# A change to a kernel

A Trainium2 kernel in raw Bass for eight cores. Each change is traced through the code before it is run; then its result is given, and at the end why.

## The inputs

From the reference program:

~~~python
kernel_name = 'mk_seq_postln_d1_jaxref_1024_9d717e'
def setup_inputs(seed: int = 0):
    np.random.seed(seed)
    _w = jnp.asarray
    def _L0_attn_setup():
        import jax, jax.numpy as jnp
        import numpy as np
        import math
        NUM_RFS = 1024
        DIM = 1024
        OUT_DIM = 1024
        B, S = (4, 2048)
        def _rfs(xw, ab, AB, gs):
            dot_products = jnp.einsum('...d,rd->...r', xw, ab[:, None] * gs)
            correction = (0.5 * jnp.sum(xw * xw, axis=-1))[..., None] * (ab * ab)
            return 1.0 / math.sqrt(NUM_RFS) * AB * jnp.exp(dot_products - correction)
        key = jax.random.key(seed)
        k1, k2, k3, k4 = jax.random.split(key, 4)
        x = jax.random.normal(k1, (B, S, DIM), dtype=jnp.float32) * 0.03
        input_weights = jax.random.normal(k2, (OUT_DIM, DIM), dtype=jnp.float32) * 0.03
        xis = jax.random.uniform(k3, (NUM_RFS,), dtype=jnp.float32) * 0.5
        proj_matrix = jax.random.normal(k4, (NUM_RFS, DIM), dtype=jnp.float32)
        return {'x': x, 'input_weights': input_weights, 'xis': xis, 'proj_matrix': proj_matrix}
    _L0_attn_in = _L0_attn_setup()
    def _L0_ffn_setup():
        import jax, jax.numpy as jnp
        import numpy as np
        DIM = 1024
        HIDDEN = 3072
        SCALE = 1.0 / 127.0
        def _dequant(w_int, dtype):
            return w_int.astype(dtype) * jnp.asarray(SCALE, dtype)
        key = jax.random.key(seed)
        k_x, k_g, k_u, k_d = jax.random.split(key, 4)
        x = jax.random.normal(k_x, (4, 2048, DIM), dtype=jnp.float32)
        w_gate = jax.random.randint(k_g, (HIDDEN, DIM), -127, 128, dtype=jnp.int32)
        w_up = jax.random.randint(k_u, (HIDDEN, DIM), -127, 128, dtype=jnp.int32)
        w_down = jax.random.randint(k_d, (DIM, HIDDEN), -127, 128, dtype=jnp.int32)
        return {'x': x, 'w_gate': w_gate, 'w_up': w_up, 'w_down': w_down}
    _L0_ffn_in = _L0_ffn_setup()
    _d = {
        "L0_attn_x": _L0_attn_in["x"],
        "L0_attn_input_weights": _L0_attn_in["input_weights"],
        "L0_attn_xis": _L0_attn_in["xis"],
        "L0_attn_proj_matrix": _L0_attn_in["proj_matrix"],
        "L0_ffn_w_gate": _L0_ffn_in["w_gate"],
        "L0_ffn_w_up": _L0_ffn_in["w_up"],
        "L0_ffn_w_down": _L0_ffn_in["w_down"],
    }
    _x0 = _d["L0_attn_x"]
    _d["L0_attn_x"] = jax.random.normal(jax.random.fold_in(jax.random.key(seed), 1), (2, 8192, 1024), dtype=_x0.dtype)
    del _x0
    return _d
~~~

## The kernel

This version passes the check below. Parts that the changes do not touch are left out, as marked.

~~~python
import math
import numpy as np
import ml_dtypes
import concourse.bass as bass
import concourse.mybir as mybir
from concourse.bass_utils import run_bass_kernel_spmd
F32 = mybir.dt.float32
BF16 = mybir.dt.bfloat16
I8 = mybir.dt.int8
AF = mybir.ActivationFunctionType
OP = mybir.AluOpType
NCORES = 8
D = 1024
H = 3072
T = 2048
TILE = 512
NT = T // TILE
NM = T // 128
DK = D // 128
RC = D // 128
HC = H // 128
HP = HC // 2
LN32 = math.log(32.0)
KB = 1024
SLOT = 7 * 1024
SBUF0 = 16512
A_BLOCK = {1: 4, 2: 5, 3: 0, 4: 1, 5: 6, 6: 3, 7: 2}
B_BLOCK = {1: 4, 2: 0, 3: 2, 4: 3, 5: 1, 6: 6, 7: 5}
SUM_OF = {6: (0, 2, OP.add), 4: (0, 1, OP.add), 5: (3, 1, OP.add),
          3: (3, 0, OP.subtract), 2: (2, 1, OP.subtract)}
SUMS = (6, 4, 5, 3, 2)
BEHIND = {3: 5, 2: 6}
def places(keys):
    return {k: n + 1 for n, k in enumerate(keys)}
FEAT_PARTS = [
    (0, (0, 1, 2, 3), (0, 1, 2, 3)), (0, (4, 5), (4, 5)),
    (1, (0, 1, 2, 3), (6, 7, 0, 1)), (1, (4, 5), (2, 3)),
    (0, (6, 7), (4, 5)), (1, (6, 7), (6, 7)),
    (2, (0, 1, 2, 3), (0, 1, 2, 3)), (2, (4, 5, 6, 7), (4, 5, 6, 7)),
    (3, (0, 1, 2, 3), (0, 1, 2, 3)),
]
FEAT_END = (3, (4, 5, 6, 7), (4, 5, 6, 7))
FEAT = places([(t, rc) for t, rcs, _ in FEAT_PARTS for rc in rcs] + [("w", rc) for rc in range(RC)]
              + [(FEAT_END[0], rc) for rc in FEAT_END[1]])
IDLE = {0: 8, 2: 2, 4: 4, 6: 9}
ON_ACT = range(7, NM - 1)
X_TODO = {8: (0, 5, 3), 9: (0, 4, 6), 10: (0, 2), 11: (1, 5, 3), 12: (1, 4, 6), 13: (1, 2)}
X_DVE = places([(0, X_TODO[i][0], o) for i in X_TODO for o in X_TODO[i][1:]] + [(1, 1, o) for o in (5, 3, 4)])
X_POOL = places([(1, 0, o) for o in (5, 3, 4, 6, 2)] + [(1, 1, o) for o in (6, 2)])
ORDER = list(range(1, HP)) + [0]
UNITS = [(0, 0), (1, 0), (0, 1), (1, 1)] + [(n, pr) for n in range(2, HP) for pr in range(2)]
END = len(UNITS) - 1
GATE_PE = places((4, 5, 1, 6, 2, 3, 7))
GATE_DVE = {0: places(("e1", "e2", "w1", "w2", "w3", "e3")),
            1: {k: 6 + v for k, v in places(("e1", "e2", "w1", "h21", "w2", "w3", "h12", "e3")).items()}}
GATE_ACT = {0: places(("c4", "g21", "g12", "g22", "g11")), 1: {"c4": 6}}
STAGES = 12
SEQ = (4, 5, 1, 3, 7, 2, 6)
S_SUMS = places([(0, 6), (0, 4), (0, 2), (0, 5), (0, 3), (1, 6), (1, 4), (1, 2), (1, 5), (1, 3)])
ADDS = places([(pr, k, m, z) for pr in range(2) for k in SEQ for m in range(4)
               for z in {4: (21,), 5: (12, 11), 1: (11,), 3: (12,), 7: (11,), 2: (21,), 6: (22,)}[k]])
POOLS = places([(pr, k, m, j) for pr in range(2) for k in SEQ for m in range(4)
                for j in range({5: 1, 1: 3, 3: 1, 2: 1}.get(k, 0))])
SQUARES = places([(pr, k, m) for pr in range(2) for k in (3, 7, 2, 6) for m in range(4)])
NORMS = places([(pr, row, m) for pr in range(2) for row in range(2) for m in range(4)])
def build_nc():
    nc = bass.Bass("TRN2", target_bir_lowering=False)
    xfm_h = nc.dram_tensor("xfm", [128, NT * 4096], F32, kind="ExternalInput")
    xtok_h = nc.dram_tensor("xtok", [T, D], F32, kind="ExternalInput")
    projT_h = nc.dram_tensor("projT", [128, 8192], F32, kind="ExternalInput")
    iwT_h = nc.dram_tensor("iwT", [128, 8192], F32, kind="ExternalInput")
    wgu_h = nc.dram_tensor("wgu", [128, HC * 2048], I8, kind="ExternalInput")
    wd_h = nc.dram_tensor("wd", [128, HC * 1024], I8, kind="ExternalInput")
    t_hbm = nc.dram_tensor("t_hbm", [128, 7, 6144], BF16, kind="Internal")
    x1_hbm = nc.dram_tensor("x1_hbm", [T, D], BF16, kind="Internal")
    xisc_h = nc.dram_tensor("xisc", [128, DK], F32, kind="ExternalInput")
    out_h = nc.dram_tensor("out", [T, D], F32, kind="ExternalOutput")
    def at(name, kb, cols, dt):
        return nc.alloc_sbuf_tensor_at(name, [128, cols], dt, offset=SBUF0 + int(kb * KB))
    mhalf = at("mhalf", 0.5, 128, BF16)
    xisc = at("xisc_sb", 1, DK, F32)
    biasx = at("biasx", 1.0625, DK, F32)
    lnst = at("lnst", 1.125, 8 * 8, F32)
    lnst2 = at("lnst2", 1.375, 8 * 16, F32)
    spare = at("spare", 1.875, DK, F32)
    proj = at("proj", 2, 8192, BF16)
    iw = at("iw", 18, 8192, BF16)
    xf = at("xf", 34, NT * 4096, BF16)
    wt = at("wt", 66, 8192, BF16)
    raw = at("raw", 82, 2 * 1024, F32)
    fe = at("fe", 82, NT * 4096, BF16)
# ... lines 92 to 108 left out
    zd = at("zd", 2, 8 * 1024, F32)
    tbuf = [at(f"tbuf{i}", kb, 6144, BF16) for i, kb in enumerate((154, 34, 178))]
    sbuf = [at(f"sbuf{i}", kb, 6144, BF16) for i, kb in enumerate((46, 166))]
    xres = at("xres", 190, 8 * 1024, BF16)
    junk2 = at("junk2", 206, 512, BF16)
    P = nc.alloc_psum_tensor("P", [128, 8 * 512], F32)
    sem = nc.alloc_semaphore
    raw_in = [sem(f"raw_in{i}") for i in range(2)]
    xis_in = sem("xis_in")
    xf_in = {(t, k): sem(f"xf_in{t}{k}") for t in range(NT) for k in range(4) if (t, k) != (0, 0)}
    pj_in = {(g, k): sem(f"pj_in{g}{k}") for g in range(2) for k in range(4) if (g, k) != (0, 0)}
    iw_in = [sem(f"iw_in{k}") for k in range(4)]
    stage_in = [sem(f"stage_in{b}") for b in range(2)]
    stage_out = [sem(f"stage_out{s}") for s in range(5)]
    ring_in = [sem(f"ring_in{s}") for s in range(2)]
    xt_in = [sem(f"xt_in{s}") for s in range(4)]
    x1_out = [sem(f"x1_out{s}") for s in range(4)]
    x1_turn = [sem(f"x1_turn{s}") for s in range(4)]
    t_in = [sem(f"t_in{b}") for b in range(3)]
    xr_in = {(row, m): sem(f"xr_in{row}{m}") for row in range(2) for m in range(4)}
    z_out = {(row, m): sem(f"z_out{row}{m}") for row in range(2) for m in range(4)}
    end_out = [sem(f"end_out{c}") for c in range(2)]
    mm_feat, mm_sx, mm_sw, mm_attn, mm_gate, mm_down = [
        sem(n) for n in ("mm_feat", "mm_sx", "mm_sw", "mm_attn", "mm_gate", "mm_down")]
    v_init, v_x0, v_bias, v_sq, v_arg, v_z, v_stat, v_x1, v_xsum, v_gate, v_ssum, v_add, v_var, v_apply = [
        sem(n) for n in ("v_init", "v_x0", "v_bias", "v_sq", "v_arg", "v_z", "v_stat", "v_x1", "v_xsum",
                         "v_gate", "v_ssum", "v_add", "v_var", "v_apply")]
    a_pj0, a_sx, a_sqw, a_sw, a_exp, a_root, a_x1, a_gate, a_sqz, a_rstd = [
        sem(n) for n in ("a_pj0", "a_sx", "a_sqw", "a_sw", "a_exp", "a_root", "a_x1", "a_gate", "a_sqz", "a_rstd")]
    g_stage, g_ring, g_xsum, g_mult, g_add = [sem(n) for n in ("g_stage", "g_ring", "g_xsum", "g_mult", "g_add")]
    def bank(b, n=1):
        return P[:, b * 512:(b + n) * 512]
    def x1_done(i):
        if i in ON_ACT:
            return a_x1, 2 * (i - ON_ACT[0] + 1)
        return v_x1, (i if i < ON_ACT[0] else ON_ACT[0]) + 1
    def x1_turned(i):
        return x1_turn[i % 4], 16 * (i // 4 + 1)
    def x1_stored(i):
        return x1_out[i % 4], 16 * (i // 4 + 1)
    def x_block(pr, i):
        if i < 4:
            row, col = ((0, 0), (1, 1), (0, 1), (1, 0))[i]
            o = (2 * pr + col) * 4096 + row * 2048
            return x1t[:, o:o + 2048]
        o = (pr * 3 + i - 4) * 2048
        return xsum[:, o:o + 2048]
    def x_half(pr, h, i):
        return x_block(pr, i).rearrange("p (dk n) -> p dk n", dk=4)[:, :, h * 256:(h + 1) * 256]
    def x_half_tokens(pr, h):
        return [8 * pr + 4 * t + 2 * h + m for t in range(2) for m in range(2)]
    def x_sum(e, pr, h, o):
        i, j, op = SUM_OF[o]
        return e.tensor_tensor(x_half(pr, h, o), x_half(pr, h, i), x_half(pr, h, j), op)
    def x_summed(pr, h, o):
        return (v_xsum, X_DVE[pr, h, o]) if (pr, h, o) in X_DVE else (g_xsum, X_POOL[pr, h, o])
    def stage_buf(s):
        return s % 2 if s < 4 else 0
    def stage_loaded(s):
        return stage_in[stage_buf(s)], 16 * ((s // 2 + 1) if s < 4 else s - 1)
    def stage_stored(s):
        return (stage_out[s], 16) if s < 4 else (stage_out[4], 16 * (s - 3))
    def stage_store(e, s):
        b = stage[stage_buf(s)]
        return e.dma_start(t_hbm[:, :, s * 512:(s + 1) * 512],
                           b[:, :].rearrange("p (k n) -> p k n", k=7)).then_inc(stage_stored(s)[0], 16)
    def ring_block(s, i, lo=0, hi=1024):
        return ring[:, s * SLOT + i * 1024 + lo:s * SLOT + i * 1024 + hi]
    def ring_loaded(n):
        return ring_in[n % 2], 16 * (n // 2 + 1)
    def ring_summed(n, w, o):
        return 10 * n + 5 * w + SUMS.index(o) + 1
    def hslot(s, half, tile):
        o = s * 4096 + half * 2048 + tile * 512
        return hact[:, o:o + 512]
    def gate_pe(u, w, k):
        return 14 * u + 7 * w + GATE_PE[k]
    def gate_dve(u, w, what):
        return 14 * u + GATE_DVE[w][what]
    def gate_act(u, w, what):
        return 6 * u + GATE_ACT[w][what]
    def gate_bufs(u, w):
        par = w * 2 + u % 2
        return ebuf[:, par * 512:(par + 1) * 512], wbuf[:, par * 512:(par + 1) * 512]
    def gate_slots(u):
        n, pr = UNITS[u]
        return {(i, j): hslot(ORDER[n], i, 2 * pr + j) for i in range(2) for j in range(2)}
    def h_block(pr, i):
        row, col = ((0, 0), (1, 1), (0, 1), (1, 0))[i]
        return hact[:, :].rearrange("p (s h t n) -> p s h t n", s=HP, h=2, t=4)[:, :, col, 2 * pr + row, :]
    S_BUF = {6: 0, 4: 1, 5: 0}
    def s_view(pr, o):
        if o < 4:
            return h_block(pr, o)
        return sbuf[S_BUF[o]][:, :].rearrange("p (s n) -> p s n", s=HP)
    def zrow(pr, row, m):
        if pr == 0:
            o = m * 2048 + row * 1024
            return zd[:, o:o + 1024].rearrange("p (c n) -> p c n", c=2)
        seg = zh[:, :].rearrange("p (s g n) -> p s g n", s=HP, g=4)
        if row == 0:
            return seg[:, 4 + 2 * m:6 + 2 * m, 2, :]
        o = m * 2048 + 1024
        return zh[:, o:o + 2 * 1024 - 512].rearrange("p (c n) -> p c n", c=3)[:, 0:3:2, :]
    def zq(pr, row, col, m):
        return zrow(pr, row, m)[:, col, :]
    def xr(row, m):
        o = row * 4096 + m * 1024
        return xres[:, o:o + 1024]
    def lcol(row, m, j):
        c = 16 * (4 * row + m) + j
        return lnst2[:, c:c + 1]
    def down_pe(i, m):
        return 4 * i + m + 1
    def applied(pr, row, m):
        return NORMS[pr, row, m]
    def sync_program(e):
# ... lines 226 to 228 left out
        def load_xt(i):
            e.dma_start(xtok[:, (i % 4) * 1024:(i % 4 + 1) * 1024],
                        xtok_h[i * 128:(i + 1) * 128, :]).then_inc(xt_in[i % 4], 16)
        def x1_away(i):
            t, m = divmod(i, 4)
            o = (i % 4) * 1024
            dst = x1t[:, t * 4096:(t + 1) * 4096].rearrange("p (dk n) -> p dk n", dk=DK)[:, :, m * 128:(m + 1) * 128]
            e.wait_ge(*x1_done(i))
            e.dma_start_transpose(dst, x1k[:, o:o + 1024]).then_inc(x1_turn[i % 4], 16)
            e.dma_start(x1_hbm[i * 128:(i + 1) * 128, :], x1k[:, o:o + 1024]).then_inc(x1_out[i % 4], 16)
# ... lines 239 to 241 left out
        for i in range(NM):
# ... lines 243 to 245 left out
            if i == 1:
                e.wait_ge(mm_feat, len(FEAT))
            if 0 < i <= ON_ACT[0]:
                x1_away(i - 1)
# ... lines 250 to 255 left out
        def load_xr(pr, row, m):
            i = 8 * pr + 4 * row + m
            e.dma_start(xr(row, m), x1_hbm[i * 128:(i + 1) * 128, :]).then_inc(xr_in[row, m], 16)
        def load_t(i):
            e.dma_start(tbuf[i % 3][:, :], t_hbm[:, B_BLOCK[SEQ[i % 7]], :]).then_inc(t_in[i % 3], 16)
# ... lines 261 to 277 left out
        def store(pr, row, m):
            i = 8 * pr + 4 * row + m
            e.wait_ge(v_apply, applied(pr, row, m))
            e.dma_start(out_h[i * 128:(i + 1) * 128, :].rearrange("p (c n) -> p c n", c=2),
                        zrow(pr, row, m)).then_inc(z_out[row, m], 16)
        for i in range(14):
            pr, k = i // 7, SEQ[i % 7]
            if i + 3 < 14:
                if k in (7, 6):
                    for m in range(2):
                        store(pr, 0 if k == 7 else 1, m)
                e.wait_ge(mm_down, down_pe(i, 3))
                load_t(i + 3)
                if k in (7, 6):
# ... lines 292 to 296 left out
            if (pr, k) == (0, 3):
                for m in range(4):
                    e.wait_ge(g_add, POOLS[0, 1, m, 2])
                    load_xr(1, 1, m)
                    load_xr(1, 0, m)
        for m in range(3):
            store(1, 1, m)
        i = NM - 1
        e.wait_ge(v_apply, applied(1, 1, 3))
        e.dma_start(out_h[i * 128:(i + 1) * 128, 0:512], zq(1, 1, 0, 3)).then_inc(end_out[0], 16)
        for row in range(2):
            for m in range(4):
                e.wait_ge(z_out[row, m], 16 if (row, m) == (1, 3) else 32)
        for c in range(2):
            e.wait_ge(end_out[c], 16)
    def gpsimd_program(e):
        def load_x(t, k):
            o = t * 4096 + k * 1024
            e.dma_start(xf[:, o:o + 1024], xfm_h[:, o:o + 1024]).then_inc(xf_in[t, k], 16)
        def load_pj(g, k):
            o = g * 4096 + k * 1024
            e.dma_start(proj[:, o:o + 1024], projT_h[:, o:o + 1024]).then_inc(pj_in[g, k], 16)
# ... lines 319 to 332 left out
        def stage_load(s):
            b = stage_buf(s)
            e.dma_start(stage[b][:, 0:2048], wd_h[:, s * 2048:(s + 1) * 2048]).then_inc(stage_in[b], 16)
        def stage_sums(s):
            b = stage[stage_buf(s)]
            e.wait_ge(*stage_loaded(s))
            for o in SUMS:
                i, j, op = SUM_OF[o]
                if o in BEHIND:
                    e.wait_ge(g_stage, 5 * s + SUMS.index(BEHIND[o]) + 1)
                e.tensor_tensor(b[:, o * 512:(o + 1) * 512], b[:, i * 512:(i + 1) * 512],
                                b[:, j * 512:(j + 1) * 512], op).then_inc(g_stage, 1)
        def load_ring(n):
            s = n % 2
            e.dma_start(ring[:, s * SLOT:s * SLOT + 4096],
                        wgu_h[:, ORDER[n] * 4096:(ORDER[n] + 1) * 4096]).then_inc(ring_in[s], 16)
        def ring_sums(n, w):
            if w == 0:
                e.wait_ge(*ring_loaded(n))
            for o in SUMS:
                i, j, op = SUM_OF[o]
                if o in BEHIND:
                    e.wait_ge(g_ring, ring_summed(n, w, BEHIND[o]))
                e.tensor_tensor(*(ring_block(n % 2, x, w * 512, w * 512 + 512) for x in (o, i, j)),
                                op).then_inc(g_ring, 1)
# ... lines 358 to 383 left out
        for u, (n, pr) in enumerate(UNITS):
# ... lines 385 to 387 left out
            e.wait_ge(v_gate, gate_dve(u, 1, "w3"))
            e.tensor_tensor(h[1, 1], wb, h[1, 1], OP.mult).then_inc(g_mult, 1)
            e.wait_ge(v_gate, gate_dve(u, 1, "e3"))
            e.tensor_tensor(h[0, 0], eb, h[0, 0], OP.mult).then_inc(g_mult, 1)
            if pr == 0:
                continue
# ... lines 394 to 404 left out
        def add(pr, k, m, j, out, a, c, op):
            return e.tensor_tensor(out, a, c, op).then_inc(g_add, 1)
        for i in range(14):
            pr, k = i // 7, SEQ[i % 7]
            for m in range(4):
                z11, z12, z21, z22 = [zq(pr, r, c, m) for r in range(2) for c in range(2)]
                x0, x1 = xr(0, m), xr(1, m)
                if k == 5:
                    e.wait_ge(xr_in[0, m], 16 * (pr + 1))
                    e.wait_ge(xr_in[1, m], 16 * (pr + 1))
                    if pr:
                        e.wait_ge(mm_down, down_pe(6, 3))
                        e.wait_ge(v_ssum, S_SUMS[0, 3])
                    else:
                        e.wait_ge(mm_gate, gate_pe(END, 1, 7))
                    add(pr, k, m, 0, z22, x1[:, 512:1024], x0[:, 512:1024], OP.subtract)
                elif k == 1:
                    e.wait_ge(v_add, ADDS[pr, 1, m, 11])
                    e.wait_ge(g_add, POOLS[pr, 5, m, 0])
                    add(pr, k, m, 0, z22, z22, z11, OP.add)
                    e.wait_ge(g_add, POOLS[pr, 1, m, 0])
                    add(pr, k, m, 1, z11, z11, x0[:, 0:512], OP.add)
                    e.wait_ge(g_add, POOLS[pr, 1, m, 1])
                    add(pr, k, m, 2, z11, z11, x1[:, 0:512], OP.subtract)
                elif k == 3:
                    e.wait_ge(v_add, ADDS[pr, 3, m, 12])
                    e.wait_ge(g_add, POOLS[pr, 1, m, 2])
                    add(pr, k, m, 0, z22, z22, z12, OP.add)
                elif k == 2:
                    e.wait_ge(v_add, ADDS[pr, 2, m, 21])
                    e.wait_ge(g_add, POOLS[pr, 3, m, 0])
                    add(pr, k, m, 0, z22, z22, z21, OP.subtract)
    def vector_program(e):
# ... lines 438 to 444 left out
        def norm_x(t):
# ... lines 446 to 448 left out
            for k in range(2):
# ... lines 450 to 455 left out
                x = xf[:, t * 4096 + a:t * 4096 + b]
                e.tensor_tensor(sqx[:, o + a:o + b], x, x, OP.mult).then_inc(v_sq, 1)
                c = o + a
                e.wait_ge(v_sq, 5 * t + 2 * k + 1)
# ... lines 460 to 464 left out
        def feat_args(t, rcs, banks):
            e.wait_ge(a_sx, t + 1)
            o = (t % 2) * 512
            for rc, b in zip(rcs, banks):
                n = FEAT[t, rc]
                s = (n - 1) % 2
                e.wait_ge(mm_feat, n)
                if n > 2:
                    e.wait_ge(a_exp, n - 2)
                e.scalar_tensor_tensor(arg[:, s * 1024:s * 1024 + 512], sbc[:, o:o + 512], xisc[:, rc:rc + 1],
                                       bank(b), OP.mult, OP.add).then_inc(v_arg, 1)
        norm_x(0)
        feat_args(*FEAT_PARTS[0])
# ... lines 478 to 484 left out
        for part in FEAT_PARTS[6:]:
            feat_args(*part)
        e.wait_ge(a_sw, 1)
        for rc in range(RC):
            n = FEAT["w", rc]
            s = (n - 1) % 2
            e.wait_ge(mm_feat, n)
            e.wait_ge(a_exp, n - 2)
            e.scalar_tensor_tensor(arg[:, s * 1024:(s + 1) * 1024], swbc[:, :], xisc[:, rc:rc + 1],
                                   bank((4 + 2 * rc) % 8, 2), OP.mult, OP.add).then_inc(v_arg, 1)
        feat_args(*FEAT_END)
        def x1_apply(i):
            o = (i % 4) * 1024
            c = 8 * (i % 8)
            e.wait_ge(a_root, 3 * i + 3)
            if i == 0:
                e.wait_ge(mm_feat, len(FEAT))
            if i >= 4:
                e.wait_ge(*x1_turned(i - 4))
                e.wait_ge(*x1_stored(i - 4))
            e.tensor_scalar(x1k[:, o:o + 1024], z1[:, (i % 3) * 1024:(i % 3 + 1) * 1024], lnst[:, c + 1:c + 2],
                            lnst[:, c + 6:c + 7], OP.add, OP.mult).then_inc(v_x1, 1)
        def x_sums(pr, h, which):
            for i in x_half_tokens(pr, h):
                e.wait_ge(*x1_turned(i))
            for o in which:
                if o in BEHIND:
                    e.wait_ge(*x_summed(pr, h, BEHIND[o]))
                x_sum(e, pr, h, o).then_inc(v_xsum, 1)
        for i in range(NM):
# ... lines 515 to 520 left out
            e.scalar_tensor_tensor(z1[:, (i % 3) * 1024:(i % 3 + 1) * 1024], bank(2 * (i % 4), 2), 1.0,
                                   xtok[:, (i % 4) * 1024:(i % 4 + 1) * 1024], OP.mult, OP.add,
                                   accum_out=col(0)).then_inc(v_z, 1)
            e.wait_ge(v_z, i + 1)
            e.tensor_scalar_mul(col(1), col(0), -1.0 / D).then_inc(v_stat, 1)
            e.wait_ge(v_stat, 3 * i + 1)
            e.scalar_tensor_tensor(col(2), col(1), -1.0, col(1), OP.mult, OP.mult).then_inc(v_stat, 1)
            e.wait_ge(v_stat, 3 * i + 2)
            e.tensor_scalar_add(col(3), col(2), 1e-5).then_inc(v_stat, 1)
            if 0 < i <= ON_ACT[0]:
                x1_apply(i - 1)
            if i in X_TODO:
                x_sums(0, X_TODO[i][0], X_TODO[i][1:])
        def gate_up(u, w):
# ... lines 535 to 538 left out
            e.wait_ge(mm_gate, gate_pe(u, w, 5))
            e.wait_ge(a_gate, gate_act(u, w, "c4"))
            e.scalar_tensor_tensor(eb, bank(bC), -sc, eb, OP.mult, OP.add).then_inc(v_gate, 1)
            e.wait_ge(mm_gate, gate_pe(u, w, 1))
            e.wait_ge(v_gate, gate_dve(u, w, "e1"))
            e.scalar_tensor_tensor(eb, bank(bA), sc, eb, OP.mult, OP.add).then_inc(v_gate, 1)
            e.wait_ge(mm_gate, gate_pe(u, w, 6))
            e.wait_ge(v_gate, gate_dve(u, w, "e2"))
            if u == 0:
                e.wait_ge(*stage_stored(3))
            if u >= 2:
                if w == 0:
                    e.wait_ge(a_gate, gate_act(u - 2, 0, "g22"))
                else:
                    e.wait_ge(g_mult, 2 * (u - 2) + 1)
            e.scalar_tensor_tensor(wb, bank(bZ), sc, eb, OP.mult, OP.add).then_inc(v_gate, 1)
            if w == 1:
                e.wait_ge(a_gate, gate_act(u, 0, "g11"))
                e.wait_ge(mm_gate, gate_pe(u, w, 2))
                e.scalar_tensor_tensor(h[1, 0], bank(bB), sc, h[1, 0], OP.mult, OP.mult).then_inc(v_gate, 1)
            e.wait_ge(mm_gate, gate_pe(u, w, 3))
            e.wait_ge(v_gate, gate_dve(u, w, "w1"))
            e.scalar_tensor_tensor(wb, bank(bC), sc, wb, OP.mult, OP.add).then_inc(v_gate, 1)
            if w == 0:
                e.wait_ge(a_gate, gate_act(u, 0, "g21"))
            e.wait_ge(v_gate, gate_dve(u, w, "w2"))
            e.scalar_tensor_tensor(wb, bank(bB), -sc, wb, OP.mult, OP.add).then_inc(v_gate, 1)
            if w == 1:
                e.scalar_tensor_tensor(h[0, 1], bank(bC), sc, h[0, 1], OP.mult, OP.mult).then_inc(v_gate, 1)
            e.wait_ge(mm_gate, gate_pe(u, w, 7))
            e.scalar_tensor_tensor(eb, bank(bA), sc, eb, OP.mult, OP.add).then_inc(v_gate, 1)
        for u in range(len(UNITS)):
            gate_up(u, 0)
# ... lines 572 to 576 left out
            if u == 0:
                x_sums(1, 1, (5,))
        def s_sum(pr, o):
            i, j, op = SUM_OF[o]
            if o in BEHIND:
                e.wait_ge(v_ssum, S_SUMS[pr, BEHIND[o]])
            e.tensor_tensor(s_view(pr, o), h_block(pr, i), h_block(pr, j), op).then_inc(v_ssum, 1)
        def add(out, b, sc, other, acc=None):
            if acc is None:
                return e.scalar_tensor_tensor(out, bank(b), sc, other, OP.mult, OP.add).then_inc(v_add, 1)
            return e.scalar_tensor_tensor(out, bank(b), sc, other, OP.mult, OP.add,
                                          accum_out=acc).then_inc(v_add, 1)
        def variance(pr, row, m, early, square_early, add_late):
            n = NORMS[pr, row, m]
            col = lambda j: lcol(row, m, j)
            e.wait_ge(a_sqz, SQUARES[pr, square_early, m])
            e.tensor_scalar(col(4), col(2 + early), 1.0 / D, 1e-5, OP.mult, OP.add).then_inc(v_var, 1)
            e.wait_ge(v_add, add_late)
            e.tensor_scalar(col(5), col(0), col(1), 1.0 / D, OP.add, OP.mult).then_inc(v_var, 1)
            e.tensor_scalar(col(6), col(0), col(1), -1.0 / D, OP.add, OP.mult).then_inc(v_var, 1)
            e.wait_ge(v_var, 4 * n - 1)
            e.scalar_tensor_tensor(col(7), col(6), col(5), col(4), OP.mult, OP.add).then_inc(v_var, 1)
        def apply(pr, row, m):
            z = zrow(pr, row, m)
            e.wait_ge(a_rstd, 2 * NORMS[pr, row, m])
            if row == 0:
                e.wait_ge(g_add, POOLS[pr, 3, m, 0])
            if (pr, row, m) == (1, 1, 3):
                for c in range(2):
                    e.tensor_scalar(z[:, c, :], z[:, c, :], lcol(row, m, 6), lcol(row, m, 9),
                                    OP.add, OP.mult).then_inc(v_apply, 1)
                return
            e.tensor_scalar(z, z, lcol(row, m, 6), lcol(row, m, 9), OP.add, OP.mult).then_inc(v_apply, 1)
        e.wait_ge(g_mult, 2 * (END - 1) + 2)
        e.wait_ge(v_gate, gate_dve(END - 1, 1, "e3"))
        e.wait_ge(mm_gate, gate_pe(END, 1, 7))
        s_sum(0, 6)
        for i in range(14):
            pr, k = i // 7, SEQ[i % 7]
            for m in range(4):
                b = (4 * i + m) % 8
                z11, z12, z21, z22 = [zq(pr, r, c, m) for r in range(2) for c in range(2)]
                x0, x1 = xr(0, m), xr(1, m)
                e.wait_ge(mm_down, down_pe(i, m))
                if k == 4:
                    e.wait_ge(xr_in[1, m], 16 * (pr + 1))
                    add(z21, b, 1.0, x1[:, 0:512])
                elif k == 5:
                    e.wait_ge(xr_in[0, m], 16 * (pr + 1))
                    add(z12, b, 1.0, x0[:, 512:1024])
                    e.wait_ge(v_add, ADDS[pr, 4, m, 21])
                    add(z11, b, -1.0, z21)
                elif k == 1:
                    e.wait_ge(v_add, ADDS[pr, 5, m, 11])
                    add(z11, b, 1.0, z11)
                elif k == 3:
                    e.wait_ge(v_add, ADDS[pr, 5, m, 12])
                    add(z12, b, 1.0, z12, lcol(0, m, 1))
                elif k == 7:
                    e.wait_ge(g_add, POOLS[pr, 1, m, 2])
                    add(z11, b, 1.0, z11, lcol(0, m, 0))
                    variance(pr, 0, m, 1, 3, ADDS[pr, 7, m, 11])
                elif k == 2:
                    e.wait_ge(v_add, ADDS[pr, 4, m, 21])
                    add(z21, b, 1.0, z21, lcol(1, m, 0))
                else:
                    e.wait_ge(g_add, POOLS[pr, 2, m, 0])
                    add(z22, b, 1.0, z22, lcol(1, m, 1))
                    variance(pr, 1, m, 0, 2, ADDS[pr, 6, m, 22])
                if k in (7, 6):
                    if m > 0:
                        apply(pr, 0 if k == 7 else 1, m - 1)
                    if m == 3:
                        apply(pr, 0 if k == 7 else 1, m)
            if k == 4:
                if pr == 1:
                    e.wait_ge(mm_down, down_pe(SEQ.index(1), 3))
                s_sum(pr, 4)
            elif k == 5:
                s_sum(pr, 2)
            elif k == 1:
                e.wait_ge(mm_down, down_pe(7 * pr + SEQ.index(5), 3))
                s_sum(pr, 5)
            elif k == 3:
# ... lines 661 to 664 left out
    def scalar_program(e):
        e.wait_ge(raw_in[1], 16)
        e.activation(proj[:, 0:1024], raw[:, 1024:2048], AF.Copy).then_inc(a_pj0, 1)
        e.wait_ge(v_init, 1)
        e.activation(lnst[:, 8:16], lnst[:, 0:8], AF.Exp)
        e.wait_ge(v_bias, 1)
        def norm_x(t, b):
            c = (t % 2) * 512
            e.wait_ge(mm_sx, t + 1)
            if t >= 2:
                e.wait_ge(v_arg, FEAT[t - 2, 7])
            e.activation(sbc[:, c:c + 512], bank(b), AF.Copy).then_inc(a_sx, 1)
        def square_w(k):
            a, b = k * 2048, (k + 1) * 2048
            e.wait_ge(iw_in[k], 16)
            e.activation(sqw[:, a:b], iw[:, a:b], AF.Square).then_inc(a_sqw, 1)
        def feats(t, rcs):
            for rc in rcs:
                n = FEAT[t, rc]
                s = (n - 1) % 2
                e.wait_ge(v_arg, n)
                e.activation(fe[:, t * 4096 + rc * 512:t * 4096 + (rc + 1) * 512], arg[:, s * 1024:s * 1024 + 512],
                             AF.Exp, bias=biasx[:, rc:rc + 1], scale=xisc[:, rc:rc + 1]).then_inc(a_exp, 1)
        norm_x(0, 7)
        feats(*FEAT_PARTS[0][:2])
# ... lines 690 to 702 left out
        e.wait_ge(mm_sw, 1)
        e.activation(swbc[:, :], bank(2, 2), AF.Copy).then_inc(a_sw, 1)
        for rc in range(RC):
            n = FEAT["w", rc]
            s = (n - 1) % 2
            e.wait_ge(v_arg, n)
            e.activation(wt[:, rc * 1024:(rc + 1) * 1024], arg[:, s * 1024:(s + 1) * 1024], AF.Exp,
                         bias=biasx[:, rc:rc + 1], scale=xisc[:, rc:rc + 1]).then_inc(a_exp, 1)
        feats(*FEAT_END[:2])
        def root(i):
            c = 8 * (i % 8)
            col = lambda j: lnst[:, c + j:c + j + 1]
            e.wait_ge(v_z, i + 1)
            e.activation(junk[:, :], z1[:, (i % 3) * 1024:(i % 3 + 1) * 1024], AF.Square,
                         accum_out=col(4)).then_inc(a_root, 1)
            e.wait_ge(v_stat, 3 * i + 3)
            e.wait_ge(a_root, 3 * i + 1)
            e.activation(col(5), col(4), AF.Ln, bias=col(3), scale=1.0 / D).then_inc(a_root, 1)
            e.wait_ge(a_root, 3 * i + 2)
            e.activation(col(6), col(5), AF.Exp, scale=-0.5).then_inc(a_root, 1)
        for i in range(NM - 1):
            root(i)
            if i in ON_ACT:
                o = (i % 4) * 1024
                c = 8 * (i % 8)
                e.wait_ge(a_root, 3 * i + 3)
                e.activation(lnst[:, c + 7:c + 8], lnst[:, c + 1:c + 2], AF.Copy,
                             scale=lnst[:, c + 6:c + 7]).then_inc(a_x1, 1)
                e.wait_ge(a_x1, 2 * (i - ON_ACT[0]) + 1)
                e.wait_ge(*x1_turned(i - 4))
                e.wait_ge(*x1_stored(i - 4))
                e.activation(x1k[:, o:o + 1024], z1[:, (i % 3) * 1024:(i % 3 + 1) * 1024], AF.Identity,
                             bias=lnst[:, c + 7:c + 8], scale=lnst[:, c + 6:c + 7]).then_inc(a_x1, 1)
        for u, (n, pr) in enumerate(UNITS):
            h = gate_slots(u)
# ... lines 738 to 740 left out
            if u >= 2:
                e.wait_ge(a_gate, gate_act(u - 2, 0, "g11"))
            e.activation(eb, bank(bB), AF.Copy, scale=1.0).then_inc(a_gate, 1)
            if u == 0:
                root(NM - 1)
# ... lines 746 to 753 left out
            e.wait_ge(mm_gate, gate_pe(u, 0, 2))
            e.activation(h[1, 0], bank(bB), AF.Silu, scale=1.0 / 127.0).then_inc(a_gate, 1)
            e.wait_ge(mm_gate, gate_pe(u, 0, 3))
            e.wait_ge(v_gate, gate_dve(u, 0, "w2"))
            e.activation(h[0, 1], bank(bC), AF.Silu, scale=1.0 / 127.0).then_inc(a_gate, 1)
            e.wait_ge(v_gate, gate_dve(u, 0, "w3"))
            e.activation(h[1, 1], wb, AF.Silu, scale=1.0 / 127.0).then_inc(a_gate, 1)
            e.wait_ge(v_gate, gate_dve(u, 0, "e3"))
            e.activation(h[0, 0], eb, AF.Silu, scale=1.0 / 127.0).then_inc(a_gate, 1)
            eb, wb = gate_bufs(u, 1)
            e.wait_ge(mm_gate, gate_pe(u, 1, 4))
            if u >= 2:
                e.wait_ge(g_mult, 2 * (u - 2) + 2)
            e.activation(eb, bank(4 + bB), AF.Copy, scale=1.0 / 16129.0).then_inc(a_gate, 1)
        def square_half(pr, k, row, col, m, added):
            e.wait_ge(v_add, added)
            n = SQUARES[pr, k, m]
            if n > 1:
                e.wait_ge(a_sqz, n - 1)
            e.activation(junk2[:, :], zq(pr, row, col, m), AF.Square,
                         accum_out=lcol(row, m, 2 + col)).then_inc(a_sqz, 1)
        def rstd(pr, row, m, k, late):
            n = NORMS[pr, row, m]
            col = lambda j: lcol(row, m, j)
            e.wait_ge(v_var, 4 * n)
            e.wait_ge(a_sqz, SQUARES[pr, k, m])
            e.activation(col(8), col(2 + late), AF.Ln, bias=col(7), scale=1.0 / D).then_inc(a_rstd, 1)
            e.wait_ge(a_rstd, 2 * n - 1)
            e.activation(col(9), col(8), AF.Exp, scale=-0.5).then_inc(a_rstd, 1)
        for i in range(14):
            pr, k = i // 7, SEQ[i % 7]
            for m in range(4):
                if k == 3:
                    square_half(pr, 3, 0, 1, m, ADDS[pr, 3, m, 12])
                elif k == 7:
                    square_half(pr, 7, 0, 0, m, ADDS[pr, 7, m, 11])
                    rstd(pr, 0, m, 7, 0)
                elif k == 2:
                    square_half(pr, 2, 1, 0, m, ADDS[pr, 2, m, 21])
                elif k == 6:
                    square_half(pr, 6, 1, 1, m, ADDS[pr, 6, m, 22])
                    rstd(pr, 1, m, 6, 1)
        i = NM - 1
        e.wait_ge(v_apply, applied(1, 1, 3) + 1)
        e.dma_start(out_h[i * 128:(i + 1) * 128, 512:1024], zq(1, 1, 1, 3)).then_inc(end_out[1], 16)
    def tensor_program(e):
        free = {b: None for b in range(8)}
        def wait_free(b):
            if free[b] is not None:
                e.wait_ge(*free[b])
        def norm_x(t, b):
            o = (t % 2) * 4096
            e.wait_ge(v_sq, 5 * t + 5)
            wait_free(b)
            e.matmul(bank(b), mhalf[:, :], sqx[:, o:o + 512], start=True, stop=False)
            e.matmul(bank(b), mhalf[:, :], sqx[:, o + 512:o + 1024], start=False, stop=True).then_inc(mm_sx, 1)
            free[b] = (a_sx, t + 1)
        def pj(rc, dk):
            if rc < 4:
                o = dk * 512 + rc * 128
            else:
                o = 4096 + (rc // 2 - 2) * 2048 + dk * 256 + (rc % 2) * 128
            return proj[:, o:o + 128]
        def feat(part, x_new=False, pj_new=None, mid=None, mid_at=6):
            t, rcs, banks = part
            for dk in range(DK):
                if dk == mid_at and mid is not None:
                    mid()
                if x_new and dk % 2 == 0:
                    if (t, dk) == (0, 0):
                        e.wait_ge(v_init, 3)
# ... lines 825 to 827 left out
                    if (t, dk) == (0, 0):
                        e.wait_ge(v_x0, 1)
                        e.wait_ge(a_pj0, 1)
                    else:
                        e.wait_ge(xf_in[t, dk // 2], 16)
# ... lines 833 to 836 left out
                for rc, b in zip(rcs, banks):
# ... lines 838 to 841 left out
                    if dk == DK - 1:
                        mm.then_inc(mm_feat, 1)
            for rc, b in zip(rcs, banks):
                free[b] = (v_arg, FEAT[t, rc])
# ... lines 846 to 855 left out
        def norm_w(b):
            for h in range(2):
                wait_free(b + h)
            for dk in range(DK):
                if dk % 2 == 0:
                    e.wait_ge(a_sqw, dk // 2 + 1)
                for h in range(2):
                    mm = e.matmul(bank(b + h), mhalf[:, :], sqw[:, dk * 1024 + h * 512:dk * 1024 + (h + 1) * 512],
                                  start=(dk == 0), stop=(dk == DK - 1))
            mm.then_inc(mm_sw, 1)
            free[b] = free[b + 1] = (a_sw, 1)
        for n in range(4):
            b0 = 4 * ((n + 1) % 2)
            for dk in range(DK):
# ... lines 870 to 874 left out
                for j in range(2):
# ... lines 876 to 881 left out
                    if dk == DK - 1:
                        mm.then_inc(mm_feat, 1)
            for j in range(2):
                free[b0 + 2 * j] = free[b0 + 2 * j + 1] = (v_arg, FEAT["w", 2 * n + j])
        feat(FEAT_END)
        for i in range(NM):
            t, m = divmod(i, 4)
            b0 = 2 * (i % 4)
            for rc in range(RC):
                if i == 0:
                    e.wait_ge(a_exp, FEAT["w", rc])
                if i == 12 and rc >= 4:
                    e.wait_ge(a_exp, FEAT[3, rc])
                for oh in range(2):
                    if rc == 0:
                        wait_free(b0 + oh)
                    o = t * 4096 + rc * 512 + m * 128
                    mm = e.matmul(bank(b0 + oh), fe[:, o:o + 128],
                                  wt[:, rc * 1024 + oh * 512:rc * 1024 + (oh + 1) * 512],
                                  start=(rc == 0), stop=(rc == RC - 1))
            mm.then_inc(mm_attn, 1)
            free[b0] = free[b0 + 1] = (v_z, i + 1)
        def product(u, w, k, b, start, stop):
# ... lines 905 to 919 left out
            for dk in range(4):
                mm = e.matmul(bank(b), ring_block(n % 2, i, w * 512 + dk * 128, w * 512 + (dk + 1) * 128),
                              x_block(pr, j)[:, dk * 512:(dk + 1) * 512],
                              start=(start and dk == 0), stop=(stop and dk == 3), skip_group_check=not start)
            mm.then_inc(mm_gate, 1)
        for u in range(len(UNITS)):
            for w in range(2):
# ... lines 927 to 932 left out
                product(u, w, 1, bA, True, True)
                wait_free(bZ)
                product(u, w, 6, bZ, True, True)
                e.wait_ge(a_gate, gate_act(u, w, "c4"))
                product(u, w, 2, bB, False, True)
                e.wait_ge(v_gate, gate_dve(u, w, "e1"))
                product(u, w, 3, bC, False, True)
                e.wait_ge(v_gate, gate_dve(u, w, "e2"))
                product(u, w, 7, bA, True, True)
                free[bZ] = (v_gate, gate_dve(u, w, "w1"))
                free[bB] = (v_gate, gate_dve(u, w, "w3"))
                free[bC] = (a_gate, gate_act(u, 0, "g12")) if w == 0 else (v_gate, gate_dve(u, w, "h12"))
                free[bA] = (v_gate, gate_dve(u, w, "e3"))
        for i in range(14):
            pr, k = i // 7, SEQ[i % 7]
            o = A_BLOCK[k]
            view = s_view(pr, o)
            tb = tbuf[i % 3]
            if k == 4:
                e.wait_ge(g_mult, 2 * (END - 1 + pr) + 2)
                e.wait_ge(v_gate, gate_dve(END - 1 + pr, 1, "e3"))
            e.wait_ge(t_in[i % 3], 16 * (i // 3 + 1))
            if o > 1:
                e.wait_ge(v_ssum, S_SUMS[pr, o])
            for m in range(4):
                b = (4 * i + m) % 8
                wait_free(b)
                for s in range(HP):
                    mm = e.matmul(bank(b), view[:, s, m * 128:(m + 1) * 128], tb[:, s * 512:(s + 1) * 512],
                                  start=(s == 0), stop=(s == HP - 1))
                mm.then_inc(mm_down, 1)
                free[b] = (v_add, ADDS[pr, k, m, {4: 21, 5: 11, 1: 11, 3: 12, 7: 11, 2: 21, 6: 22}[k]])
    with nc.Block() as block:
        block.sync(sync_program)
        block.gpsimd(gpsimd_program)
        block.vector(vector_program)
        block.scalar(scalar_program)
        block.tensor(tensor_program)
    return nc
_NC_CACHE = None
def _get_nc():
    global _NC_CACHE
    if _NC_CACHE is None:
        _NC_CACHE = build_nc()
    return _NC_CACHE
def kernel(L0_attn_x, L0_attn_input_weights, L0_attn_xis, L0_attn_proj_matrix,
           L0_ffn_w_gate, L0_ffn_w_up, L0_ffn_w_down):
    x = np.asarray(L0_attn_x, dtype=np.float32)
    iw = np.asarray(L0_attn_input_weights, dtype=np.float32)
    xis = np.asarray(L0_attn_xis, dtype=np.float32)
    proj = np.asarray(L0_attn_proj_matrix, dtype=np.float32)
    wg = np.asarray(L0_ffn_w_gate, dtype=np.int32)
    wu = np.asarray(L0_ffn_w_up, dtype=np.int32)
    wd = np.asarray(L0_ffn_w_down, dtype=np.int32)
    def pack(mT, nchunk):
        f = mT.shape[1]
        return np.ascontiguousarray(
            mT.reshape(nchunk, 128, f).transpose(1, 0, 2).reshape(128, nchunk * f))
# ... lines 991 to 1017 left out
~~~

## The check

Each version is built for the chip and then run in the instruction-level simulator with its race detector on. The run must end, and the outputs must be finite and agree with the reference within bounds. A version can fail by a data race, a semaphore race, a deadlock, NaN or inf, wrong values, a read of memory that it has not written, or a refusal by the build. The simulator fills memory that was never written with NaN and refuses most reads of bytes that still belong to an earlier tile.

## Change 1, to the kernel above

~~~diff
--- before.py
+++ after.py
@@ -58,10 +58,11 @@
 SEQ = (4, 5, 1, 3, 7, 2, 6)
 S_SUMS = places([(0, 6), (0, 4), (0, 2), (0, 5), (0, 3), (1, 6), (1, 4), (1, 2), (1, 5), (1, 3)])
 ADDS = places([(pr, k, m, z) for pr in range(2) for k in SEQ for m in range(4)
-               for z in {4: (21,), 5: (12, 11), 1: (11,), 3: (12,), 7: (11,), 2: (21,), 6: (22,)}[k]])
+               for z in {4: (21,), 5: (12, 11), 1: (11,), 3: (12,), 7: (11,), 2: (21,), 6: (22,)}[k]]
+              + ["end"])
 POOLS = places([(pr, k, m, j) for pr in range(2) for k in SEQ for m in range(4)
                 for j in range({5: 1, 1: 3, 3: 1, 2: 1}.get(k, 0))])
-SQUARES = places([(pr, k, m) for pr in range(2) for k in (3, 7, 2, 6) for m in range(4)])
+SQUARES = places([(pr, k, m) for pr in range(2) for k in (3, 7, 2, 6) for m in range(4)] + ["end"])
 NORMS = places([(pr, row, m) for pr in range(2) for row in range(2) for m in range(4)])
 def build_nc():
     nc = bass.Bass("TRN2", target_bir_lowering=False)
@@ -133,8 +134,8 @@
     v_init, v_x0, v_bias, v_sq, v_arg, v_z, v_stat, v_x1, v_xsum, v_gate, v_ssum, v_add, v_var, v_apply = [
         sem(n) for n in ("v_init", "v_x0", "v_bias", "v_sq", "v_arg", "v_z", "v_stat", "v_x1", "v_xsum",
                          "v_gate", "v_ssum", "v_add", "v_var", "v_apply")]
-    a_pj0, a_sx, a_sqw, a_sw, a_exp, a_root, a_x1, a_gate, a_sqz, a_rstd = [
-        sem(n) for n in ("a_pj0", "a_sx", "a_sqw", "a_sw", "a_exp", "a_root", "a_x1", "a_gate", "a_sqz", "a_rstd")]
+    a_pj0, a_sx, a_sqw, a_sw, a_exp, a_root, a_x1, a_gate, a_sqz, a_rstd, a_end = [
+        sem(n) for n in ("a_pj0", "a_sx", "a_sqw", "a_sw", "a_exp", "a_root", "a_x1", "a_gate", "a_sqz", "a_rstd", "a_end")]
     g_stage, g_ring, g_xsum, g_mult, g_add = [sem(n) for n in ("g_stage", "g_ring", "g_xsum", "g_mult", "g_add")]
     def bank(b, n=1):
         return P[:, b * 512:(b + n) * 512]
@@ -601,12 +602,33 @@
             e.wait_ge(a_rstd, 2 * NORMS[pr, row, m])
             if row == 0:
                 e.wait_ge(g_add, POOLS[pr, 3, m, 0])
-            if (pr, row, m) == (1, 1, 3):
-                for c in range(2):
-                    e.tensor_scalar(z[:, c, :], z[:, c, :], lcol(row, m, 6), lcol(row, m, 9),
-                                    OP.add, OP.mult).then_inc(v_apply, 1)
-                return
             e.tensor_scalar(z, z, lcol(row, m, 6), lcol(row, m, 9), OP.add, OP.mult).then_inc(v_apply, 1)
+        def end(b):
+            z = zq(1, 1, 1, 3)
+            col = lambda j: lcol(1, 3, j)
+            e.wait_ge(g_add, POOLS[1, 2, 3, 0])
+            e.scalar_tensor_tensor(z[:, 0:256], bank(b)[:, 0:256], 1.0, z[:, 0:256], OP.mult, OP.add,
+                                   accum_out=col(1)).then_inc(v_add, 1)
+            n = 4 * (len(NORMS) - 1)
+            e.wait_ge(a_sqz, SQUARES[1, 2, 3])
+            e.tensor_scalar(col(4), col(2), 1.0 / D, 1e-5, OP.mult, OP.add).then_inc(v_var, 1)
+            e.wait_ge(v_add, ADDS[1, 6, 3, 22])
+            e.tensor_scalar(col(5), col(0), col(1), -1.0 / D, OP.add, OP.mult).then_inc(v_var, 1)
+            apply(1, 1, 2)
+            e.wait_ge(a_sqz, SQUARES[1, 6, 3])
+            e.wait_ge(v_var, n + 1)
+            e.tensor_scalar_add(col(13), col(4), col(3)).then_inc(v_var, 1)
+            e.wait_ge(mm_down, down_pe(13, 3) + 1)
+            e.scalar_tensor_tensor(z[:, 256:512], bank((b + 1) % 8)[:, 0:256], 1.0, z[:, 256:512], OP.mult, OP.add,
+                                   accum_out=col(10)).then_inc(v_add, 1)
+            e.wait_ge(v_add, ADDS["end"])
+            e.wait_ge(v_var, n + 2)
+            e.scalar_tensor_tensor(col(6), col(10), -1.0 / D, col(5), OP.mult, OP.add).then_inc(v_var, 1)
+            e.wait_ge(v_var, n + 4)
+            e.scalar_tensor_tensor(col(7), col(6), col(6), col(13), OP.mult, OP.subtract).then_inc(v_var, 1)
+            e.wait_ge(a_rstd, 2 * len(NORMS))
+            z = zq(1, 1, 0, 3)
+            e.tensor_scalar(z, z, col(6), col(9), OP.add, OP.mult).then_inc(v_apply, 1)
         e.wait_ge(g_mult, 2 * (END - 1) + 2)
         e.wait_ge(v_gate, gate_dve(END - 1, 1, "e3"))
         e.wait_ge(mm_gate, gate_pe(END, 1, 7))
@@ -618,6 +640,9 @@
                 z11, z12, z21, z22 = [zq(pr, r, c, m) for r in range(2) for c in range(2)]
                 x0, x1 = xr(0, m), xr(1, m)
                 e.wait_ge(mm_down, down_pe(i, m))
+                if (i, m) == (13, 3):
+                    end(b)
+                    continue
                 if k == 4:
                     e.wait_ge(xr_in[1, m], 16 * (pr + 1))
                     add(z21, b, 1.0, x1[:, 0:512])
@@ -780,6 +805,24 @@
             e.activation(col(8), col(2 + late), AF.Ln, bias=col(7), scale=1.0 / D).then_inc(a_rstd, 1)
             e.wait_ge(a_rstd, 2 * n - 1)
             e.activation(col(9), col(8), AF.Exp, scale=-0.5).then_inc(a_rstd, 1)
+        def end():
+            z = zq(1, 1, 1, 3)
+            col = lambda j: lcol(1, 3, j)
+            for c, key in enumerate(((1, 6, 3), "end")):
+                e.wait_ge(v_add, ADDS[1, 6, 3, 22] if c == 0 else ADDS["end"])
+                e.wait_ge(a_sqz, SQUARES[key] - 1)
+                e.activation(junk2[:, 0:256], z[:, c * 256:(c + 1) * 256], AF.Square, scale=1.0 / 32,
+                             accum_out=col(3 if c == 0 else 11)).then_inc(a_sqz, 1)
+            n = len(NORMS)
+            e.wait_ge(v_var, 4 * n + 1)
+            e.wait_ge(a_sqz, SQUARES["end"])
+            e.activation(col(8), col(7), AF.Ln, bias=col(11), scale=-1.0).then_inc(a_rstd, 1)
+            e.wait_ge(a_rstd, 2 * n - 1)
+            e.activation(col(9), col(8), AF.Exp, scale=-0.5).then_inc(a_rstd, 1)
+            e.wait_ge(a_rstd, 2 * n)
+            e.activation(col(12), col(6), AF.Copy, scale=col(9)).then_inc(a_end, 1)
+            e.wait_ge(a_end, 1)
+            e.activation(z, z, AF.Identity, bias=col(12), scale=col(9)).then_inc(a_end, 1)
         for i in range(14):
             pr, k = i // 7, SEQ[i % 7]
             for m in range(4):
@@ -790,11 +833,13 @@
                     rstd(pr, 0, m, 7, 0)
                 elif k == 2:
                     square_half(pr, 2, 1, 0, m, ADDS[pr, 2, m, 21])
+                elif (i, m) == (13, 3):
+                    end()
                 elif k == 6:
                     square_half(pr, 6, 1, 1, m, ADDS[pr, 6, m, 22])
                     rstd(pr, 1, m, 6, 1)
         i = NM - 1
-        e.wait_ge(v_apply, applied(1, 1, 3) + 1)
+        e.wait_ge(a_end, 2)
         e.dma_start(out_h[i * 128:(i + 1) * 128, 512:1024], zq(1, 1, 1, 3)).then_inc(end_out[1], 16)
     def tensor_program(e):
         free = {b: None for b in range(8)}
@@ -957,10 +1002,16 @@
             for m in range(4):
                 b = (4 * i + m) % 8
                 wait_free(b)
-                for s in range(HP):
-                    mm = e.matmul(bank(b), view[:, s, m * 128:(m + 1) * 128], tb[:, s * 512:(s + 1) * 512],
-                                  start=(s == 0), stop=(s == HP - 1))
-                mm.then_inc(mm_down, 1)
+                parts = 2 if (i, m) == (13, 3) else 1
+                width = 512 // parts
+                for c in range(parts):
+                    if c == 1:
+                        wait_free((b + 1) % 8)
+                    for s in range(HP):
+                        o = s * 512 + c * width
+                        mm = e.matmul(bank((b + c) % 8)[:, 0:width], view[:, s, m * 128:(m + 1) * 128],
+                                      tb[:, o:o + width], start=(s == 0), stop=(s == HP - 1))
+                    mm.then_inc(mm_down, 1)
                 free[b] = (v_add, ADDS[pr, k, m, {4: 21, 5: 11, 1: 11, 3: 12, 7: 11, 2: 21, 6: 22}[k]])
     with nc.Block() as block:
         block.sync(sync_program)
~~~

### Trace

1. Hunks in diff order.
 - `ADDS` and `SQUARES` each get a last key `"end"`.
 - One new semaphore, `a_end`.
 - Vector `apply` loses its (1,1,3) two-column branch. New `end(b)` touches `zq(1,1,1,3)`, `zq(1,1,0,3)`, PSUM banks b and b+1, columns 0-13 of `lcol(1,3,·)`, and `v_add`, `v_var`, `v_apply`.
 - The vector loop calls `end(b)` at (13,3) and continues.
 - New scalar `end()` touches `zq(1,1,1,3)`, `junk2`, columns 3, 6-9, 11, 12, and `a_sqz`, `a_rstd`, `a_end`.
 - The scalar loop calls it at (13,3). The last scalar DMA now waits `a_end` 2.
 - The tensor engine splits tile (13,3) into two 256-wide groups in two banks, each incrementing `mm_down`.

2. Constants. Per `pr`, `ADDS` holds 4·(1+2+1+1+1+1+1) = 32 keys, so `ADDS[1,6,3,22]` = 64 and `ADDS["end"]` = 65. `SQUARES` has 16 per `pr`: `[1,2,3]` = 28, `[1,6,3]` = 32, `["end"]` = 33. `NORMS` has 16 keys: `[1,1,2]` = 15, `[1,1,3]` = 16. Earlier keys keep their numbers because the additions come last.

3. Tensor side. At (13,3), b = 55 % 8 = 7 and the second bank is 0. Who used bank 0 last? i=12, m=0 gives 48 % 8 = 0, while i=13 uses 4, 5, 6, 7. So `free[0]` is `(v_add, ADDS[1,2,0,21])`, and `wait_free((b + 1) % 8)` waits for that read. Each group starts at s=0 and stops at s=HP-1. The slices `tb[:, s*512 + c*256 : +256]` cover both halves. `o` is overwritten in the loop, but `if o > 1` and `view` were evaluated before it and the next trip resets it. `mm.then_inc` sits inside `for c`, so `mm_down` goes 55, 56, 57.

4. PSUM conflict: the vector engine reads bank 7 while the tensor engine writes bank 0. The Trainium skill's PSUM page makes a collision a matter of the same bank and quadrant, and these banks differ. The bank 7 read follows `mm_down` ≥ 56, by which time the c=0 group is done. The bank 0 read follows `e.wait_ge(mm_down, down_pe(13, 3) + 1)` = 57. Matmuls finish in program order, so neither count can be met early.

5. Vector `end`, first half. `e.wait_ge(g_add, POOLS[1, 2, 3, 0])` orders the pool's `z22 - z21` before the add into `z[:, 0:256]`. Only one tensor input comes from PSUM. The sum goes to column 1 and `v_add` becomes 64.

6. Vector `v_var` count. Fifteen norms give 60 before `end`. The increments are col4 → 61, col5 → 62, col13 → 63, col6 → 64, col7 → 65. Reads of own results:
 - col5 reads columns 0 and 1 after `v_add` 64.
 - col13 reads col4 after n+1 = 61 and col3 after `a_sqz` 32.
 - col6 reads col10 after `v_add` 65 and col5 after n+2 = 62.
 - col7 reads col6 and col13 after n+4 = 64.
 Each same-engine read therefore has its semaphore; by the VectorE page the pipeline drain does not cover read-after-write.

7. Who writes the other columns? Column 2 comes from `square_half(pr, 2, 1, 0, m, ...)`, waited at `a_sqz` 28. Column 3 comes from scalar `end`, c=0, at `a_sqz` 32. Column 11 comes from c=1 and is read only by the scalar engine after `a_sqz` 33. `lnst2` has 8·16 = 128 columns and `lcol(1,3,13)` is 16·7+13 = 125, which fits.

8. Scalar `end`. For c=0: `v_add` ≥ 64, `a_sqz` ≥ 31, square columns 0-255, giving 32. For c=1: `v_add` ≥ 65, `a_sqz` ≥ 32, square columns 256-511, giving 33. `junk2` is rewritten only after the previous count. While the vector engine adds into columns 256-511, the c=0 square reads only 0-255, so the two are disjoint.

9. Scalar statistics. Does `4 * n + 1` = 65 match? Yes, col7 is the 65th. Ln follows `v_var` 65 and `a_sqz` 33, and raises `a_rstd` from 30 to 31. Exp waits 31 and gives 32. The Copy waits 32 and reads col6, which preceded increment 65. Identity waits `a_end` 1 for col12 and raises it to 2.

10. Arithmetic. `scale=1.0 / 32` inside Square gives z²/1024, and D is 1024. So col13 = (sum of the z21 squares)/D + 1e-5 + q1/D. col6 = -(s0+s1+s2)/D, the negative mean. col7 = mean² - col13. Ln of -col7 + col11 is E[z²] - mean² + 1e-5, the variance plus epsilon. Is the Ln argument's sign right? col7 is subtracted through `scale=-1.0` and col11 added through the bias, so the argument is positive. col12 = -mean·rstd, and Identity yields z·rstd - mean·rstd. The vector half yields (z - mean)·rstd. Both halves agree.

11. Overwrites in place. Identity writes all of `zq(1,1,1,3)`: the vector writes are ordered by `v_add` 65 and the scalar squares by `a_sqz` 33. The vector's last `tensor_scalar` writes `zq(1,1,0,3)`: its square was waited at 28 and the pool's reader of z21 by the `g_add` wait. It reads col9 after `a_rstd` 32 and col6 after the earlier `v_var` 64 wait. Could old `pr` = 0 readers of columns 6-9 still be pending? `apply(0,1,3)` lies far earlier on the vector queue than the add behind `v_add` 65, for which the vector engine waits before it writes col6, and than the 65th `v_var` increment, for which the scalar engine waits before it writes col9; and its `a_rstd` wait followed the Ln read of old col7. That closes it.

12. Removed branch. It gave `v_apply` 16 and 17. Now `apply(1, 1, 2)` gives 15 and the last statement 16. The sync engine waits `applied(1, 1, 3)` = 16 before storing columns 0-511, which is exactly that write. Nothing printed still waits for 17, since the scalar DMA now waits `a_end` 2. That DMA reads the half written by Identity, whose completion is the second increment. `continue` skips the old `apply` at m=3 and m-1, and `end` itself makes the m=2 call, so no norm is lost or doubled. `end_out[1]` still gets its 16.

13. Deadlock. Could the two engines hold each other?
 - Vector `apply(1,1,2)` needs `a_rstd` 30. The scalar engine issues that before its `end`, needing only `v_var` 60.
 - Vector needs `a_sqz` 32, which needs `v_add` 64, already issued.
 - Scalar c=1 needs `v_add` 65, which needs `mm_down` 57, whose tensor wait is on an i=12 add.
 - Scalar then needs `v_var` 65, issued before the vector's wait on `a_rstd` 32.
 The chain runs one way.

14. Semaphores and operands. Each touched counter (`v_add`, `v_var`, `v_apply`, `a_sqz`, `a_rstd`, `a_end`, `mm_down`) is raised by one engine in order. The printed allocations come to 106, plus one, under the 256 on the core, of which some are reserved. Copy with a pointer scale and Identity with pointer bias and scale are legal ScalarE forms by the skill's ACTIVATE page. PSUM writes stay fp32 by matmul. The 256-wide groups fit a bank.

15. Weighing. Left-out lines in `sync_program` and `scalar_program` come before this tail, and no suspicion rests on them. The riskiest new access is the read of bank 0 with the in-place update of `z[:, 256:512]`, closed by `e.wait_ge(mm_down, down_pe(13, 3) + 1)` and the `g_add` wait. Next is the scalar read of col7, closed by count 65. No step found a fault, so the forecast is a pass.

Verdict before the run: it passes the check (chance of passing: 90 in 100).

### Result

The version passed the check. It also gave the right result on a Trainium2 chip.

## Why change 1 passed

A near version failed with a data race:

~~~text
PsumBankConflict: PSUM bank conflict (core 0): DVE READ(P) and the earlier PE WRITE(P) both use PSUM bank 7, partitions 0-31, and nothing orders them: the earlier instruction is PE instruction #2715 and engine DVE is only synchronized with PE instructions through #2703.
Prior Instruction I-6940 :  PE Matmult out=[dt.float32@P_set+3840:[[4096, 128], [1, 256]]] in=[dt.bfloat16@tbuf1_75_set+5888:[[6144, 128], [1, 256]], dt.bfloat16@hact_66_set+46976:[[49152, 128], [1, 128]]] start_tensor_calc=False stop_tensor_calc=True tile_size=(128, 128) tile_position=(0, 0)  update:S[mm_down]++1
[cut]
~~~

From that version to this one:

~~~diff
--- before.py
+++ after.py
@@ -620,5 +620,5 @@
             e.tensor_scalar_add(col(13), col(4), col(3)).then_inc(v_var, 1)
             e.wait_ge(mm_down, down_pe(13, 3) + 1)
-            e.scalar_tensor_tensor(z[:, 256:512], bank(b)[:, 256:512], 1.0, z[:, 256:512], OP.mult, OP.add,
+            e.scalar_tensor_tensor(z[:, 256:512], bank((b + 1) % 8)[:, 0:256], 1.0, z[:, 256:512], OP.mult, OP.add,
                                    accum_out=col(10)).then_inc(v_add, 1)
             e.wait_ge(v_add, ADDS["end"])
@@ -1006,7 +1006,9 @@
                 width = 512 // parts
                 for c in range(parts):
+                    if c == 1:
+                        wait_free((b + 1) % 8)
                     for s in range(HP):
                         o = s * 512 + c * width
-                        mm = e.matmul(bank(b)[:, c * width:(c + 1) * width], view[:, s, m * 128:(m + 1) * 128],
+                        mm = e.matmul(bank((b + c) % 8)[:, 0:width], view[:, s, m * 128:(m + 1) * 128],
                                       tb[:, o:o + width], start=(s == 0), stop=(s == HP - 1))
                     mm.then_inc(mm_down, 1)
~~~

The place most likely to break is the vector engine's first-half read, `bank(b)[:, 0:256]`. It starts once `mm_down` reaches 56, while TensorE goes on with the second half.

In this version the second group writes `bank((b + c) % 8)[:, 0:width]`. With b = 55 % 8 = 7 that is bank 0, so the read of bank 7 and the running writes use different banks.

The near version put both halves in bank 7, and its message shows the result. The write at `P_set+3840` is column 256 of bank 7 (7·512 = 3584). It carries `stop_tensor_calc=True`, and it is PE #2715. DVE is synchronized only through #2703, twelve matmuls earlier, which is one group of `HP` = 12. The reader's instruction is cut, but the first-half add is the only PSUM read that the vector engine issues between its waits for 56 and 57. The `mm_down` 57 wait stands in both versions and covers only the second-half read.

The rule is the PSUM page's: two engines in one bank and quadrant collide even at disjoint columns. The message agrees.

Moving to bank 0 also needs `wait_free((b + 1) % 8)`. It waits for `v_add` 57, the last read of bank 0, where bank 7's own wait asks only 56. A version with two banks but without that wait is not run.

The trace in hindsight. The forecast was right. Step 4 decided it, with step 3's bank numbers: the reads of bank 7 and the writes of bank 0 never share a bank. Step 13 is false in "needing only `v_var` 60": `rstd(1,1,2)` also waits `a_sqz` 31, and its Exp waits `a_rstd` 29. These come from earlier scalar work, so the chain still runs one way. Step 1 is too wide in "columns 0-13": the vector `end` never touches columns 8, 11 and 12, which the scalar `end` uses.

Step 15 credits the 57 wait for the riskiest access; the near version has that wait too and failed, so the separate bank is what mattered for the first-half read. The run settles the printed waits on this schedule, and the chip result was right. Step 15 set the left-out lines aside without resting on them.

To carry over. When one matmul tile is split by columns, so that the parts share their quadrants, and another engine reads the first part while TensorE writes the second, check that the parts lie in different PSUM banks and that the second bank's last reader is waited for; disjoint columns of one bank do not suffice.
